# A change to a kernel

A Trainium2 kernel in raw Bass. Each change is traced through the code before it is run; then its result is given, and at the end why.

## The inputs

From the reference program:

~~~python
kernel_name = 'mk_prb_d2_jaxref_r8_7fa0b8'
~~~

The reference program's inputs, by name, type and shape:

~~~text
L0_attn_x: float32 [8, 512, 128]
L0_attn_Wk: float32 [128, 128]
L0_attn_Wq: float32 [128, 128]
L0_attn_Wv: float32 [128, 128]
L0_attn_Wo: float32 [128, 128]
L0_attn_bo: float32 [128]
L0_attn_kln_w: float32 [8]
L0_attn_kln_b: float32 [8]
L0_attn_qln_w: float32 [8]
L0_attn_qln_b: float32 [8]
L0_ffn_norm_gamma: float32 [128]
L0_ffn_slot_norm_gamma: float32 [128]
L0_ffn_slot_embeds: float32 [8, 64, 128]
L0_ffn_w1: float32 [8, 128, 512]
L0_ffn_b1: float32 [8, 512]
L0_ffn_w2: float32 [8, 512, 128]
L0_ffn_b2: float32 [8, 128]
L1_attn_w_q12: float32 [128, 256]
L1_attn_w_k12: float32 [128, 256]
L1_attn_w_v: float32 [128, 128]
L1_attn_lambda_q1: float32 [128]
L1_attn_lambda_k1: float32 [128]
L1_attn_lambda_q2: float32 [128]
L1_attn_lambda_k2: float32 [128]
L1_ffn_ln1_weight: float32 [128]
L1_ffn_ln1_bias: float32 [128]
L1_ffn_ln2_weight: float32 [128]
L1_ffn_ln2_bias: float32 [128]
L1_ffn_qkv_weight: float32 [256, 128]
L1_ffn_proj_weight: float32 [128, 128]
L1_ffn_router_weight: float32 [128, 8]
L1_ffn_moe_w1: float32 [8, 128, 512]
L1_ffn_moe_w2: float32 [8, 512, 128]
~~~

## The kernel

This version passes the check below. Parts that the changes do not touch are left out, as marked.

~~~python
from contextlib import ExitStack
import concourse.bass as bass
from concourse import mybir
ALU = mybir.AluOpType
ACT = mybir.ActivationFunctionType
F32 = mybir.dt.float32
F32R = mybir.dt.float32r
BF16 = mybir.dt.bfloat16
I32 = mybir.dt.int32
X = mybir.AxisListType.X
P = 128
B, T, D = 8, 512, 128
NT = T // P
TILES = B * NT
H, HD = 16, 8
ES, EXP, SLOTS = 512, 8, 64
HID = 512
NJ = HID // P
EPS = 1e-5
NEG = -1.0e30
PT_AT = (0, T, 2 * T - P, 3 * T - 3 * P)
KV, S1 = 8, 8
CHUNK = 8
PAIRS = TILES // 2
A_TURN_BANKS = (0, 1, 6, 7)
RW = D + 2
# ... lines 27 to 42 stand in the diff
NG = H // G
PART_AT = ((slice(0, 3), slice(3, 6, 2), 4), (slice(2, 5), slice(1, 6, 4), 0))
# ... lines 45 to 50 stand in the diff
        for time, item in times:
            if time < ahead:
                time += length
                self.early.add(item)
            items.append((time, item))
        self.order = [item for _, item in sorted(items)]
# ... lines 57 to 63 stand in the diff
        item = (kind, g % self.period, i)
        length = len(self.streams[stream])
        back = ahead + g // self.period - (item in self.early)
        n = self.streams[stream].index(item) + 1 if back else self.place(stream, it, item)
        return it * length + ((2 + back) * length + n)
    def place_before(self, stream, item, step, first, last=False):
        names = self.streams[stream]
        n = names.index(item)
        if first:
            earlier = [x for x in names[n % step:n:step] if x in self.early]
            return (earlier[-1], False) if earlier else (None, False)
        here = [x for x in names[n % step:n:step] if not (last and x in self.early)]
        if here:
            return here[-1], False
        return names[-1 - (len(names) - 1 - n) % step], True
    def value(self, stream, it, item, earlier):
        length = len(self.streams[stream])
        n = self.streams[stream].index(item) + 1 if earlier else self.place(stream, it, item)
        return it * length + ((1 if earlier else 2) * length + n)
class Skip:
    def __init__(self, rounds, eng, sem, stream, times=1):
        self.eng, self.sem, self.names, self.times = eng, sem, rounds.streams[stream], times
        self.early = rounds.early
        self.past(-len(self.names))
    def past(self, given):
# ... lines 89 to 91 left out
        if n > given:
            if given > 0:
                self.eng.wait_ge(self.sem, self.times * (len(self.names) + given))
            self.eng.sem_inc(self.sem, self.times * (n - given))
    def after(self, item):
        self.past(self.names.index(item) + 1)
AHEAD = 16.5
PG = 2 * NG
# ... lines 100 to 104 left out
def item_times():
    for g in range(PG):
        for kind, times in OF_GROUP.items():
            for i, time in enumerate(times):
# ... lines 109 to 112 left out
    for b in range(PG // NG):
        for kind, times in OF_BATCH.items():
            for n, time in enumerate(times):
                yield 8 * NG * b + time, (kind, b, n)
B_ROUNDS = Rounds(item_times(), AHEAD, PG, 8 * PG, {
# ... lines 118 to 124 left out
def first_round():
    times = [(time, item) for time, item in item_times() if time < AHEAD]
    times += [(OUT_FROM + OUT_STEP * n, ("out", n // NT, n % NT)) for n in range(TILES)]
    return [item for _, item in sorted(times)]
# ... lines 129 to 147 left out
def c_item_times():
    for b in range(2):
        for kind, times in OF_ROUTER.items():
            for u, time in enumerate(times):
# ... lines 152 to 219 left out
class Plan:
    def __init__(self, times, streams):
        times = list(times)
        self.order = [item for _, item in sorted(times)]
        self.act_order = [item for _, item in sorted((time + EXP_LATER * (item[0] == "s"), item) for time, item in times)]
# ... lines 225 to 241 left out
def build(nc, x_in, wqkv_in, wo_in, bo_in, qlnw_in, qlnb_in, klnw_in, klnb_in, gam_in, sgam_in, slots_in,
# ... lines 243 to 245 left out
    with ctx:
# ... lines 247 to 395 left out
        pr_ = D1("pr", [P, NT, T])
# ... lines 397 to 457 left out
        @block.sync
        def _(sp):
            for c in range(4):
                sp.dma_start(x[:, 8 * c:8 * c + 8, :], x_in[8 * c * P:(8 * c + 8) * P, :].rearrange(
                    "(i p) d -> p i d", p=P)).then_inc(s_x[c], 16)
            sp.dma_start(wo[:], wo_in).then_inc(s_w, 16)
            sp.dma_start(bo[:], bo_in.partition_broadcast(P)).then_inc(s_w, 16)
            sp.dma_start(b1[:], b1_in).then_inc(s_w, 16)
            sp.dma_start(b2[:], b2_in).then_inc(s_w, 16)
            def expert_weights(pr, par):
                sp.dma_start(w1[:, par, :], w1_in[bass.ds(pr * (2 * P) + par * P, P), :]).then_inc(C_w[par], 16)
                sp.dma_start(w2[:, par, :, :], w2_in[bass.ds(pr * (2 * HID) + par * HID, HID), :].rearrange(
                    "(j p) d -> p j d", p=P)).then_inc(C_w[par], 16)
            expert_weights(0, 0)
            expert_weights(0, 1)
            def store_comb(hb):
                for par in range(2):
# ... lines 475 to 484 stand in the diff
            for par in range(2):
                sp.wait_ge(C_cw[par], 16 * (B // 2) + 16)
            def stage_comb(b):
                if b >= 2:
                    sp.wait_ge(C_op, NT * (b - 1))
                sp.dma_start(cst[:, b % 2, :, :].rearrange("p m n -> p (m n)"), comb_dram[b]).then_inc(C_st[b % 2], 16)
            for b in range(2):
                stage_comb(b)
            key_skips = [Skip(B_ROUNDS, sp, B_kp[g], f"K{g}", 32) for g in range(NG)]
            sp.wait_ge(B_kz, 1)
            def spread_keys(it, first, last=False):
                skips = key_skips
                for item in b_items(first, last):
                    kind, g, n = item
                    if kind == "out" and n == NT - 1 and g + 2 < B:
                        stage_comb(g + 2)
                    if kind != "K":
                        continue
                    sp.wait_ge(B_me, B_ROUNDS.passed("misc", it, item in EARLY, kind, g, 0))
                    for r in range(2):
                        rows = slice(QL * r, QL * r + QL)
                        sp.dma_start(kp[rows, g % NG, :, r, :], kt_[rows, g % 2]).then_inc(B_kp[g % NG], 16)
# ... lines 507 to 513 stand in the diff
                sp.wait_ge(B_kp[g], 32 * (2 * (B // 2 + 2) - 1))
            sp.sem_inc(B_end, 1)
            sp.wait_ge(B_end, 5)
            sp.dma_start(lnc[:], lnc_in).then_inc(D_ln, 16)
            sp.dma_start(wqkv1[:], wqkv1_in).then_inc(D_ln, 16)
            sp.dma_start(wqk[:, 0:2 * D], wq12_in).then_inc(D_in, 16)
            sp.dma_start(wqk[:, 2 * D:4 * D], wk12_in).then_inc(D_in, 16)
            sp.dma_start(wv[:], wv_in).then_inc(D_in, 16)
            for n in range(4):
                sp.dma_start(lam[:, n, :], lams_in[n, :].partition_broadcast(P)).then_inc(D_in, 16)
            sp.dma_start(wproj[:], wproj_in).then_inc(D_in, 16)
            sp.dma_start(wr[:], wr_in).then_inc(D_in, 16)
            sp.wait_ge(D_z, 1)
            for e in range(EXP):
                sp.dma_start(rows_dram[e * CAP:(e + 1) * CAP, :].rearrange("(p n) d -> p n d", p=P),
                             zeros[:].unsqueeze(1).broadcast_to([P, CAP // P, RW])).then_inc(D_z, 16)
            for k in range(2):
                sp.dma_start(y_dram[k * B * T:(k + 1) * B * T, :].rearrange("(p n) d -> p n d", p=P),
                             zeros[:, 0:D].unsqueeze(1).broadcast_to([P, TILES, D])).then_inc(D_z, 16)
            for k in range(2):
                sp.dma_start(y_late[k][:, :].rearrange("(p n) d -> p n d", p=P),
                             zeros[:, 0:D].unsqueeze(1).broadcast_to([P, TILES, D])).then_inc(D_z, 16)
            sp.wait_ge(F_var, 1)
            def load_weights(pr, par):
                sp.dma_start(gw1[:, par, :], mw1_in[bass.ds(pr * (2 * P) + par * P, P), :]).then_inc(G_w[par], 16)
                sp.dma_start(gw2[:, par, :, :], mw2_in[bass.ds(pr * (2 * HID) + par * HID, HID), :].rearrange(
                    "(j p) d -> p j d", p=P)).then_inc(G_w[par], 16)
            def load_rows(pr, par):
                sp.dma_start(xe[:, par, :, :], rows_dram[bass.ds(pr * (2 * CAP) + par * CAP, CAP), :].rearrange(
                    "(p n) d -> p n d", p=P)).then_inc(G_x[par], 16)
            for par in range(2):
                load_weights(0, par)
            sp.wait_ge(F_sc, 16 * 2 * TILES)
# ... lines 547 to 553 stand in the diff
                    load_rows(pr, par)
                    sp.wait_ge(G_yp, G_ROUNDS.passed("y", pr - 1, False, "y", par, 2))
                    load_weights(pr, par)
                    sp.wait_ge(G_zs[par], pr * (16 * CT))
                    sp.sem_inc(G_zf, 1)
            for par in range(2):
                sp.wait_ge(G_zs[par], 16 * CT * (EXP // 2 - 1))
            for b in range(B):
                for k in range(2):
                    sp.dma_start(xs[:, b, k, :, 0:D], y_dram[(k * B + b) * T:(k * B + b + 1) * T, :].rearrange(
                        "(t p) d -> p t d", p=P)).then_inc(G_bk[b // 2], 16)
            sp.wait_ge(G_zs[0], 16 * CT * (EXP // 2))
            for c in range(B // 2):
                sp.dma_start(y[:, 2 * c * NT:(2 * c + 2) * NT, :], y_late[0][2 * c * T:(2 * c + 2) * T, :].rearrange(
                    "(t p) d -> p t d", p=P)).then_inc(G_bs[c], 16)
            for b in range(B):
                sp.wait_ge(G_xr, b + 1)
                sp.dma_start(out[b * T:(b + 1) * T, :].rearrange("(i p) d -> p i d", p=P),
# ... lines 572 to 574 left out
        def _(pool):
# ... lines 576 to 612 left out
            def pool_round(it, first, last=False):
# ... lines 614 to 621 left out
                def normed(item, n, padded, ready):
# ... lines 623 to 626 left out
                    if step == 0:
                        pool.wait_ge(B_mf, B_ROUNDS.passed("misc", it, ahead, "KZ"[1 - n], NG * b + NG - 1 - PG, 0))
# ... lines 629 to 652 left out
                for item in b_items(first, last):
# ... lines 654 to 662 left out
                        if first:
                            skips.after(item)
                    elif kind == "nk":
                        normed(item, 1, ks, B_ks)
                    elif kind == "nq":
                        normed(item, 0, qs, B_qs)
                    elif kind == "nv":
                        pool.wait_ge(B_pv, B_ROUNDS.passed("pv", it, ahead, "pv", NG * b + NG - 1 - PG, NT - 1))
                        pool.sem_inc(turns, 1)
                        i0 = (it + ahead) * (2 * NT) + b * NT
                        for t in range(NT):
                            ins = g.tensor_copy(vp[:, b, t, :].rearrange("p (h s) -> p h s", s=SL)[:, :, 0:HD],
                                                qkv[:, bass.ds(i0 + t, 1), 2 * D:3 * D].squeeze(1)
                                                .rearrange("p (h c) -> p h c", c=HD))
                        ins.then_inc(B_v, 1)
                    else:
                        if first:
                            pool.wait_ge(C_os, NT * (b + 1) + 4)
# ... lines 681 to 690 stand in the diff
            own.link(g.memset(zeros[:], 0.0))
            g.iota(zeros[:, D:D + 1].bitcast(I32), pattern=[[0, 1]], base=2 * B * T, channel_multiplier=0).then_inc(D_z, 1)
            own.link(g.memset(sc[:], NEG))
            pool.wait_ge(D_in, 16 * 9)
            g.tensor_scalar(wqk[:, 0:2 * D], wqk[:, 0:2 * D], DSCALE, 0.0, ALU.mult, ALU.add).then_inc(D_wq, 1)
            g.memset(tri[:], 1.0)
            own.link(g.memset(ones[:], 1.0))
            g.affine_select(out=tri[:], in_=tri[:], compare_op=ALU.is_gt, fill=0.0, base=0, pattern=[[1, P]],
                            channel_multiplier=-1).then_inc(F_const, 1)
            g.iota(desc[:], pattern=[[-1, EXP]], base=EXP, channel_multiplier=0,
                   allow_small_or_imprecise_dtypes=True).then_inc(F_const, 1)
            g.iota(first_row[:], pattern=[[CAP, EXP]], base=0, channel_multiplier=0,
                   allow_small_or_imprecise_dtypes=True).then_inc(F_const, 1)
            for k in range(2):
                g.iota(ids[:, k, :], pattern=[[P, TILES]], base=k * B * T, channel_multiplier=1).then_inc(F_const, 1)
            def group_products(k, n):
                j, par = divmod(k, 2)
                s_ = SEEN[par][n]
# ... lines 709 to 768 left out
            for e in range(EXP):
                pr, par = divmod(e, 2)
                pool.wait_ge(G_x[par], pr * 16 + 16)
# ... lines 772 to 785 left out
                for c, (n0, n) in enumerate(CHUNKS):
                    pool.wait_ge(G_ys, G_ROUNDS.passed("y", pr, False, "y", par, c))
# ... lines 788 to 793 left out
        def _(dve):
# ... lines 795 to 855 left out
            def dve_round_c(it, first, last=False):
                skips = {"g": Skip(C_ROUNDS, dve, C_xg, "g"), "l": Skip(C_ROUNDS, dve, C_mx, "l"),
                         "d": Skip(C_ROUNDS, dve, C_sh, "d"), "s": Skip(C_ROUNDS, dve, C_sd2, "s"), "td": Skip(C_ROUNDS, dve, C_td, "td")} if first else None
                for item in C_ROUNDS.order:
# ... lines 860 to 891 left out
                        wait(C_tp, "turn", "k", b - 1, 0)
                        own.link(v.tensor_reduce(least[:], turned[:].rearrange("p (j t) -> p j t", j=4), X, ALU.max, negate=True))
                        v.tensor_tensor(diag, ident[:].unsqueeze(1).broadcast_to([P, 4, P]),
                                        least[:].unsqueeze(2).broadcast_to([P, 4, P]), ALU.mult).then_inc(C_td, 1)
                    elif kind == "d":
                        wait(C_ta, "ta", "k", b, 0)
                        wait(C_ex, "l", "l", b, u)
                        if u == D_ORDER[0]:
                            wait(C_sp, "s", "s", b - 1, 1)
                        v.tensor_tensor(disp[:, u, :], bank[2 + u][:], below, ALU.add).then_inc(C_sh, 1)
                    else:
                        wait(C_sp, "s", "s", b, u)
                        if u == 0:
                            wait(C_tp, "turn", "z", b - 1, 0)
                        out = bank[6 + u][:, 0:2 * (D + 1)].rearrange("p (j d) -> p j d", d=D + 1)
                        own.link(v.reciprocal(dsums[:, u, :], out[:, :, D]))
                        v.tensor_tensor(sln[:, 2 * u:2 * u + 2, :], out[:, :, 0:D],
                                        dsums[:, u, :].unsqueeze(2).broadcast_to([P, 2, D]), ALU.mult).then_inc(C_sd2, 1)
# ... lines 910 to 919 stand in the diff
            v.reciprocal(crs[:], csum[:, 0:TILES]).then_inc(C_crs, 1)
# ... lines 921 to 927 stand in the diff
                        dve.wait_ge(C_pp, pr * 2 + 2)
                    v.tensor_scalar(pair[:, :, par * SLOTS:(par + 1) * SLOTS],
                                    bank[4 + par][:].rearrange("p (b s) -> p b s", b=B),
                                    b2[:, bass.ds(pr * 2 + par, 1)], None, ALU.add).then_inc(C_es, 1)
            dve.wait_ge(C_crs, 1)
            def add_experts(b, t):
                i = b * NT + t
                dve.wait_ge(C_op, i + 1)
                v.scalar_tensor_tensor(out=x[:, i, :], in0=bank[OUT_BANK[i]][:, 0:D], scalar=crs[:, i:i + 1], in1=x[:, i, :],
                                       op0=ALU.mult, op1=ALU.add).then_inc(C_os, 1)
            def dve_round(it, first, last=False):
                skips = {"q": Skip(B_ROUNDS, dve, B_mx, "q"), "rows": Skip(B_ROUNDS, dve, B_m, "rows")} if first else None
                def max_q(item):
                    _, g, i = item
                    qt, hp = divmod(i, 2)
                    dve.wait_ge(B_s1, B_ROUNDS.passed("q", it, item in EARLY, "q", g, i))
                    v.tensor_reduce(mneg[:, g % 2, qt, 2 * hp:2 * hp + 2], banks2[pair_of_banks(item)][:, :, 0:(qt + 1) * P],
                                    X, ALU.max, negate=True).then_inc(B_mx, 1)
# ... lines 946 to 980 left out
                for item in b_items(first, last):
# ... lines 982 to 993 left out
                        normalise(g)
                    elif kind == "W" and last and g == PG - 1:
                        deviations_of(FIRST_BATCHES, 1)
                        residual(g, stats=False)
                    elif kind == "W":
                        residual(g)
            FIRST_BATCHES, LAST_BATCH = slice(0, TILES - NT), slice(TILES - NT, TILES)
            def variances_of(tiles):
                v.tensor_copy(sd[:, tiles], st[:, tiles, 1]).then_inc(D_var, 1)
            def deviations_of(tiles, n):
                if tiles == FIRST_BATCHES:
                    variances_of(tiles)
                dve.wait_ge(D_sd, n)
                own.link(v.reciprocal(rstd[:, tiles], sd[:, tiles]))
                own.link(v.tensor_tensor(var2[:, tiles], rstd[:, tiles], rstd[:, tiles], ALU.mult))
                v.tensor_tensor(var2[:, tiles], var2[:, tiles], st[:, tiles, 1], ALU.mult).then_inc(D_var, 1)
            def second_deviations_of(tiles, n):
# ... lines 1011 to 1020 stand in the diff
            second_deviations_of(FIRST_BATCHES, 2)
            def last_batch_stats():
                for t in range(NT):
                    ins = v.bn_stats(bn6[:, t, :], x[:, TILES - NT + t, :])
                own.link(ins)
                for t in range(NT):
                    ins = v.bn_aggr(st[:, TILES - NT + t, :], bn6[:, t, :])
                own.link(ins)
                variances_of(LAST_BATCH)
            y4 = y[:].rearrange("p (b t) d -> p b t d", t=NT)
            rst24 = rst2[:].rearrange("p (b t) -> p b t", t=NT)
            def centred(q):
                b0, t0 = 2 * (q % 4), 2 * (q // 4)
                for i in (b0 * NT + t0, b0 * NT + t0 + 1, (b0 + 1) * NT + t0, (b0 + 1) * NT + t0 + 1):
                    ins = v.tensor_scalar(y[:, i, :], x[:, i, :], st[:, i, 0:1], rstd[:, i:i + 1], ALU.subtract, ALU.mult)
                own.link(ins)
            def norm_rows(q):
                b0, t0 = 2 * (q % 4), 2 * (q // 4)
# ... lines 1039 to 1228 left out
            def dve_round_g(it, first, last=False):
                skips = {"t": Skip(G_ROUNDS, dve, G_ts, "t"), "y": Skip(G_ROUNDS, dve, G_ys, "y")} if first else None
                for item in G_ROUNDS.order:
# ... lines 1232 to 1245 left out
                            own.link(v.tensor_copy(w1h[:, e, :], gw1[:, e, :]))
                            own.link(v.tensor_tensor(w1l[:, e, :], gw1[:, e, :], w1h[:, e, :].bitcast(F32), ALU.subtract))
                        cols = slice(n0 * P, (n0 + n) * P)
                        own.link(v.tensor_copy(xh[:, e, cols], xe_c))
                        v.tensor_tensor(xl[:, e, cols], xe_c, xh[:, e, cols].bitcast(F32), ALU.subtract).then_inc(G_ts, 1)
                        dve.wait_ge(G_ts, G_ROUNDS.passed("t", it, ahead, "t", e, c))
                    else:
                        dve.wait_ge(G_yp, G_ROUNDS.passed("y", it, ahead, "y", e, c))
                        if c == 0:
                            dve.wait_ge(G_zf, it * 2 + (e + 1))
                            dve.wait_ge(G_id, it * 2 + (e + 1))
                        v.tensor_tensor(yo[:, e, n0:n0 + n, :], bank[4 + (3 * e + c) % 2][:, 0:n * D].rearrange(
                            "p (n d) -> p n d", d=D), she[:, e, n0:n0 + n].unsqueeze(2).broadcast_to([P, n, D]),
                            ALU.mult).then_inc(G_ys, 1)
                    if first:
                        skips[kind].after(item)
                    if last and item == ("t", 1, 2):
                        dve.wait_ge(F_xo, 1)
# ... lines 1264 to 1273 stand in the diff
            for b in range(B):
                dve.wait_ge(G_bs[b // 2], 16)
                ins = v.tensor_tensor(x[:, rows_of(b), :], x[:, rows_of(b), :], y[:, rows_of(b), :], ALU.add)
            own.link(ins)
            for b in range(B):
                dve.wait_ge(G_bl[b], 16)
                v.tensor_tensor(x[:, rows_of(b), :], x[:, rows_of(b), :], od[:, rows_of(b), :], ALU.add).then_inc(G_xr, 1)
        @block.scalar
        def _(act):
            a = nc.scalar
            own = Chain(act, act_own)
            act.dma_start(wqkv[:], wqkv_in).then_inc(A_win, 16)
            act.dma_start(gam[:], gam_in.partition_broadcast(P)).then_inc(C_in, 16)
            act.dma_start(sgam[:], sgam_in.partition_broadcast(P)).then_inc(C_in, 16)
            act.dma_start(se[:], slots_in.rearrange("(i p) d -> p i d", p=P)).then_inc(C_in, 16)
            act.wait_ge(s_const, 2)
            def turned(pair):
                act.wait_ge(A_xTp, pair + 1)
# ... lines 1292 to 1323 left out
            def act_round_c(it, first, last=False):
                skips = {"l": Skip(C_ROUNDS, act, C_ex, "l"), "d": Skip(C_ROUNDS, act, C_dx, "d"),
                         "ta": Skip(C_ROUNDS, act, C_ta, "ta")} if first else None
                for item in C_ROUNDS.order:
# ... lines 1328 to 1338 left out
                        elif kind == "k":
                            wait(C_sh, "d", "d", b - 1, D_ORDER[-1])
                            a.copy(below, src).then_inc(C_ta, 1)
                        elif kind == "z":
                            a.copy(slotsT[:, bass.ds((it + ahead) * 2 + b, 1), :].squeeze(1), src).then_inc(C_ta, 1)
                        else:
                            if u == U_ORDER[0]:
                                act.wait_ge(C_cw[b], it * 16 + 16 * (1 + ahead))
                            a.copy(comb[:, b, :, u * P:(u + 1) * P], src.rearrange("p (m n) -> p m n", m=4)
                                   ).then_inc(C_ta, 1)
                    elif kind == "l":
                        wait(C_mx, "l", "l", b, u)
                        wait(C_tp, "turn", "u", b - 1, u)
                        a.activation(ec[:, u, :], bank[2 + u][:], ACT.Exp, bias=nmax[:, u:u + 1],
                                     accum_out=csum[:, bass.ds((it + ahead) * (2 * NT) + b * NT + u, 1)]).then_inc(C_ex, 1)
                    else:
                        wait(C_sh, "d", "d", b, u)
                        a.activation(disp[:, u, :], disp[:, u, :], ACT.Exp).then_inc(C_dx, 1)
# ... lines 1357 to 1363 stand in the diff
            a.activation(rst8[:], rst8[:], ACT.Sqrt, bias=eps[:, 0:1], scale=1.0 / HD).then_inc(A_sd, 1)
            for n, w in enumerate((qlnw_in, klnw_in, qlnb_in, klnb_in)):
# ... lines 1366 to 1372 stand in the diff
                        act.wait_ge(C_hp, at(pr, par, NJ, j + 1))
                        a.activation(hT[:, j, :], bank[j][:], ACT.Gelu,
                                     bias=b1[:, bass.ds(pr * (2 * NJ) + (par * NJ + j), 1)]).then_inc(C_hs, 1)
                for q in range(2):
                    act.wait_ge(C_pp, pr * 2 + (q + 1) + 2)
                    a.copy(eo[:, 4 * q:4 * q + 4, bass.ds(pr, 1), :].squeeze(2),
                           bank[6 + q][:].rearrange("p (b d) -> p b d", b=4)).then_inc(C_ps, 1)
            act.wait_ge(C_ps, 8 + 2)
            def act_round(it, first, last=False):
                skips = {n: Skip(B_ROUNDS, act, s_, n) for n, s_ in (("k", B_ex), ("ot", B_ot), ("misc", B_me))} if first else None
                def turned(item, dst):
                    kind, g, _ = item
                    act.wait_ge(B_mf, B_ROUNDS.passed("misc", it, item in EARLY, kind, g, 0))
                    if kind == "K":
                        act.wait_ge(B_kp[(g - 2) % NG], 32 * B_ROUNDS.passed(f"K{(g - 2) % NG}", it, item in EARLY, "K", g - 2, 0))
                    a.copy(dst, bank[6][:] if kind == "A" else bank[6][:].bitcast(BF16)).then_inc(B_me, 1)
                def expo(item):
                    _, g, i = item
# ... lines 1391 to 1397 left out
                    _, g, kt = item
                    act.wait_ge(B_pv, B_ROUNDS.passed("pv", it, item in EARLY, "pv", g, kt))
                    a.copy(ot[:, g % 2, :], bank[7][:]).then_inc(B_ot, 1)
                for item in b_items(first, last):
                    kind, g, i = item
                    if kind == "k":
                        if first and g == 0 and i == 0:
                            act.wait_ge(C_os, TILES + 4)
                        expo(item)
                        if first:
                            skips["k"].after(item)
                    elif kind == "pv" and i == NT - 1:
                        out_T(item)
                        if first:
                            skips["ot"].after(item)
                    elif kind in ("K", "Q", "Z", "A"):
                        turned(item, {"K": kt_[:, g % 2].rearrange("p a t -> p (a t)"), "Q": qt1[:, g % 2].rearrange("p a t -> p (a t)"),
                                      "Z": qt2[:, g % 2].rearrange("p a t -> p (a t)"), "A": aT[:]}[kind])
# ... lines 1416 to 1422 stand in the diff
            a.activation(root[:], eps[:], ACT.Sqrt)
            for n, tiles in enumerate((slice(0, TILES - NT), slice(TILES - NT, TILES))):
                act.wait_ge(D_var, 2 * n + 1)
                a.activation(sd[:, tiles], sd[:, tiles], ACT.Sqrt, bias=eps[:, 0:1]).then_inc(D_sd, 1)
                act.wait_ge(D_var, 2 * n + 2)
                a.activation(var2[:, tiles], var2[:, tiles], ACT.Sqrt, bias=eps[:, 0:1]).then_inc(D_sd, 1)
            act.wait_ge(B_end, 5)
            act.wait_ge(D_ln, 16 * 2)
            def turned(item):
                kind, a_, m = item
                src = misc_bank(D_PLAN.nth("misc", *item))
                act.wait_ge(D_mf, D_PLAN.nth("full", *item))
                if kind == "L":
                    if a_ >= 2:
                        act.wait_ge(D_mf, D_PLAN.nth("full", "Q", a_ - 2, 1))
                    ins = a.activation(lyT[:, a_ % 2, :], src, ACT.Identity, scale=lnc[:, 0:1], bias=lnc[:, 1:2])
                elif kind == "Q":
                    i = (2 * (a_ % 4) + m) * NT + 2 * (a_ // 4)
# ... lines 1441 to 1514 left out
                elif kind == "d":
                    act.wait_ge(F_d, a_ + 1)
                    gap = e2[:, a_ * 2 * NT:(a_ + 1) * 2 * NT]
                    a.activation(gap, gap, ACT.Exp).then_inc(F_e, 1)
            act.wait_ge(D_sq, B)
            a.activation(oms[:], oms[:], ACT.Sqrt, bias=eps[:, 0:1], scale=1.0 / D).then_inc(D_rms, 1)
            def act_round_g(it, first):
                if first:
                    Skip(G_ROUNDS, act, G_hs, "h", NJ)
                    return
                for item in G_ROUNDS.order:
                    kind, e, c = item
                    if kind != "h":
                        continue
                    n = CHUNKS[c][1] * P
                    act.wait_ge(G_yp, G_ROUNDS.passed("y", it, False, "y", (3 * e + c - 2) // 3, (c - 2) % 3))
                    for m in range(NJ):
# ... lines 1532 to 1538 stand in the diff
                act.dma_start(od[:, b * NT:(b + 1) * NT, :], y_late[1][b * T:(b + 1) * T, :].rearrange(
                    "(t p) d -> p t d", p=P)).then_inc(G_bl[b], 16)
        @block.tensor
        def _(pe):
            t_ = nc.tensor
            pe.wait_ge(s_const, 2)
            def turn(pair):
                if pair % (CHUNK // 2) == 0:
                    pe.wait_ge(s_x[pair // (CHUNK // 2)], 16)
                if pair >= 4:
                    pe.wait_ge(A_xTs, pair - 3)
                for i in range(2):
                    ins = t_.transpose(bank[A_TURN_BANKS[pair % 4]][:, i * P:(i + 1) * P], x[:, 2 * pair + i, :], ident[:])
                ins.then_inc(A_xTp, 1)
            turn(0)
            turn(1)
            pe.wait_ge(s_const, 3)
            pe.wait_ge(A_wc, 1)
# ... lines 1557 to 1574 left out
            def pe_round_c(it, first, last=False):
                skips = {"turn": Skip(C_ROUNDS, pe, C_tp, "turn"), "l": Skip(C_ROUNDS, pe, C_lg, "l"),
                         "s": Skip(C_ROUNDS, pe, C_sp, "s")} if first else None
                for item in C_ROUNDS.order:
# ... lines 1579 to 1606 left out
                            ins = t_.matmul(dst[:], ones_c[:], diag.rearrange("p j d -> p (j d)"), start=True, stop=True)
                        for n, blk in enumerate(blocks):
                            ins = t_.transpose(dst[:, n * P:(n + 1) * P], blk, ident[:])
                        ins.then_inc(C_tp, 1)
                    elif kind == "l":
                        wait(C_sh, "d", "d", b - 1, u)
                        if u == 0:
                            wait(C_ta, "ta", "x", b, 0)
                        t_.matmul(bank[2 + u][:], xgT[:, b, u * P:(u + 1) * P], snT[:], start=True, stop=True).then_inc(C_lg, 1)
                    else:
                        wait(C_dx, "d", "d", b, D_ORDER[-1])
                        wait(C_sd2, "s", "s", b - 1, u)
                        for j in range(2):
                            for t in range(NT):
                                ins = t_.matmul(bank[6 + u][:, j * (D + 1):(j + 1) * (D + 1)],
                                                disp[:, t, (2 * u + j) * P:(2 * u + j + 1) * P], xg1[:, b, t, :],
                                                start=(t == 0), stop=(t == NT - 1))
                        ins.then_inc(C_sp, 1)
# ... lines 1625 to 1631 stand in the diff
            pe.wait_ge(C_ta, c_total("ta"))
            skips = {n: Skip(B_ROUNDS, pe, s_, n) for n, s_ in (("q", B_s1), ("k", B_s2), ("pv", B_pv), ("misc", B_mf))}
# ... lines 1634 to 1640 stand in the diff
                    for j in range(NJ):
                        pe.wait_ge(C_hs, at(pr, par, NJ, j + 1))
                        t_.matmul(bank[j][:], w1[:, par, j * P:(j + 1) * P], slotsT[:, :, bass.ds(e, SLOTS)],
                                  start=True, stop=True).then_inc(C_hp, 1)
                    pe.wait_ge(C_es, at(pr, par, 1, 1))
                    for j in range(NJ):
                        pe.wait_ge(C_hs, at(pr, par, NJ, j + 1) + 4)
                        ins = t_.matmul(bank[4 + par][:], w2[:, par, j, :], hT[:, j, :], start=(j == 0),
                                        stop=(j == NJ - 1))
                    ins.then_inc(C_ep, 1)
                pe.wait_ge(C_es, pr * 2 + 4)
                for bb in range(B):
                    if bb % 4 == 0:
                        pe.wait_ge(C_ps, pr * 2 + (bb // 4 + 1))
                    ins = t_.transpose(bank[6 + bb // 4][:, (bb % 4) * P:(bb % 4 + 1) * P], pair[:, bb, :], ident[:])
                    if bb % 4 == 3:
                        ins.then_inc(C_pp, 1)
            pe.wait_ge(C_ps, 8 + 2)
# ... lines 1659 to 1675 left out
            def pe_round(it, first, last=False):
# ... lines 1677 to 1757 left out
                            ins = t_.transpose(dst, blocks[t], ident[:])
                    ins.then_inc(B_mf, 1)
                for item in b_items(first, last):
                    kind, g, i = item
                    if kind in ("m", "nk", "nq", "nv", "nb"):
                        continue
                    if kind == "out":
                        sum_experts(g, i)
                        continue
                    if kind == "q":
                        scores_q(item)
                    elif kind == "k":
                        scores_k(item)
                    elif kind == "pv":
                        weigh_values(item)
                    else:
                        through_bank_6(item)
                    if first:
# ... lines 1776 to 1782 stand in the diff
            pe.wait_ge(D_ln, 16 * 2)
            def through_misc(item):
                kind, a_, m = item
                n = D_PLAN.nth("misc", *item)
                dst = misc_bank(n)
                old = D_PLAN.back("misc", item, 3)
                if old and old[0] in D_BY_ACT:
                    pe.wait_ge(D_ma, D_PLAN.nth("act", *old))
                elif old:
                    pe.wait_ge(D_md, D_PLAN.nth("dve", *old))
                if kind == "L":
                    pe.wait_ge(D_ly, a_ + 1)
                    for t in range(NT):
                        ins = t_.transpose(dst[:, t * P:(t + 1) * P], ly[:, a_ % 4, t, :], ident[:])
                elif kind == "Q":
                    pe.wait_ge(D_ma, D_PLAN.nth("act", "L", a_, 0))
                    for t in range(2):
                        k = (2 * m + t) * P
# ... lines 1801 to 1880 left out
            def pe_round_g(it, first, last=False):
# ... lines 1882 to 1885 left out
                for item in G_ROUNDS.order:
# ... lines 1887 to 1902 left out
                            skip.after(item)
                    elif kind == "h":
                        if c == 0:
                            pe.wait_ge(G_w[e], it * 32 + 32)
                        pe.wait_ge(G_ts, G_ROUNDS.passed("t", it, False, "t", e, c))
                        e1, c1 = (3 * e + c - 1) // 3, (c - 1) % 3
                        for m in range(NJ):
                            pe.wait_ge(G_hs, NJ * G_ROUNDS.passed("h", it, False, "h", e1, c1) - (NJ - 1 - m))
                            for i, (w_, x_) in enumerate(((w1h, xh), (w1l, xh), (w1h, xl))):
                                ins = t_.matmul(bank[m][:, 0:n * P], w_[:, e, m * P:(m + 1) * P],
                                                x_[:, e, n0 * P:(n0 + n) * P], start=(i == 0), stop=(i == 2))
                            ins.then_inc(G_hp, 1)
                    else:
                        pe.wait_ge(G_ys, G_ROUNDS.passed("y", it, False, "y", (3 * e + c - 2) // 3, (c - 2) % 3))
                        pe.wait_ge(G_hs, NJ * G_ROUNDS.passed("h", it, False, "h", e, c))
                        for t in range(n):
                            for m in range(NJ):
                                ins = t_.matmul(bank[4 + alt][:, t * D:(t + 1) * D], gh[:, alt, m, t * P:(t + 1) * P],
# ... lines 1921 to 1927 stand in the diff
    import numpy as np
    a = {k: np.asarray(v) for k, v in i.items()}
    c = np.ascontiguousarray
    q1 = a["L1_ffn_qkv_weight"].reshape(KV, 4, HD, D)
    q1 = c(np.concatenate([q1[:, 0].reshape(-1, D), q1[:, 1].reshape(-1, D), q1[:, 2].reshape(-1, D),
                           q1[:, 3].reshape(-1, D)]).T)
    pj = a["L1_ffn_proj_weight"].T.reshape(KV, 2, HD, D).transpose(1, 0, 2, 3).reshape(D, D)
    return {
        "x_in": a["L0_attn_x"].reshape(B * T, D),
        "wqkv_in": c(np.concatenate([a["L0_attn_Wq"], a["L0_attn_Wk"], a["L0_attn_Wv"]], 1)),
        "wo_in": a["L0_attn_Wo"], "bo_in": a["L0_attn_bo"],
        "qlnw_in": a["L0_attn_qln_w"], "qlnb_in": a["L0_attn_qln_b"],
        "klnw_in": a["L0_attn_kln_w"], "klnb_in": a["L0_attn_kln_b"],
        "gam_in": a["L0_ffn_norm_gamma"], "sgam_in": a["L0_ffn_slot_norm_gamma"],
        "slots_in": a["L0_ffn_slot_embeds"].reshape(ES, D),
        "w1_in": a["L0_ffn_w1"].reshape(EXP * D, HID),
        "b1_in": c(a["L0_ffn_b1"].reshape(EXP * NJ, P).T), "w2_in": a["L0_ffn_w2"].reshape(EXP * HID, D),
        "b2_in": c(a["L0_ffn_b2"].T),
# ... lines 1946 to 1965 left out
~~~

## The check

Each version is built for the chip and then run in the instruction-level simulator with its race detector on. The run must end, and the outputs must be finite and agree with the reference within bounds. A version can fail by a data race, a semaphore race, a deadlock, NaN or inf, wrong values, a read of memory that it has not written, or a refusal by the build. The simulator fills memory that was never written with NaN and refuses most reads of bytes that still belong to an earlier tile.

## Change 1, to the kernel above

~~~diff
--- before.py
+++ after.py
@@ -27,16 +27,11 @@
 CAP = 1280
 class Chain:
     def __init__(self, eng, sem):
-        self.eng, self.sem, self.start, self.n, self.it, self.per = eng, sem, 0, 0, 0, 0
-    def loop(self, it, per):
-        self.start, self.n, self.it, self.per = self.start + self.n, 0, it, per
-    def end_loop(self, times):
-        assert self.n == self.per, (self.n, self.per)
-        self.start, self.n, self.it, self.per = self.start + times * self.per, 0, 0, 0
+        self.eng, self.sem, self.n = eng, sem, 0
     def link(self, ins):
         self.n += 1
         ins.then_inc(self.sem, 1)
-        self.eng.wait_ge(self.sem, self.it * self.per + (self.start + self.n))
+        self.eng.wait_ge(self.sem, self.n)
 def at(half, par, per, n):
     return half * (2 * per) + (par * per + n)
 G = 4
@@ -45,6 +40,7 @@
 MAX_AT = 6 * HD
 SL = 32
 QL = 64
+LAST_ROUND = B // 2 - 1
 class Rounds:
     def __init__(self, times, ahead, period, length, streams):
         items, self.early, self.period = [], set(), period
@@ -57,7 +53,7 @@
         self.streams = {name: [x for x in self.order if belongs(x)] for name, belongs in streams.items()}
     def place(self, stream, it, item):
         names = self.streams[stream]
-        if isinstance(it, int) and it >= 0:
+        if it == LAST_ROUND:
             names = [x for x in names if x not in self.early]
         return names.index(item) + 1
     def passed(self, stream, it, ahead, kind, g, i):
@@ -475,10 +471,10 @@
                     sp.wait_ge(C_ta, C_ROUNDS.passed("ta", hb, False, "u", par, U_ORDER[-1]))
                     sp.dma_start(comb_dram[bass.ds(hb * 2 + par, 1)].squeeze(0),
                                  comb[:, par, :, :].rearrange("p m n -> p (m n)")).then_inc(C_cw[par], 16)
-            with sp.Fori(0, B // 2 - 1) as hb:
+            for hb in range(B // 2 - 1):
                 store_comb(hb)
             store_comb(B // 2 - 1)
-            with sp.Fori(1, EXP // 2) as pr:
+            for pr in range(1, EXP // 2):
                 for par in range(2):
                     sp.wait_ge(C_ep, at(pr, par, 1, 0))
                     expert_weights(pr, par)
@@ -507,7 +503,7 @@
                     if first:
                         skips[g % NG].after(item)
             spread_keys(-1, True)
-            with sp.Fori(0, B // 2 - 1) as it:
+            for it in range(B // 2 - 1):
                 spread_keys(it, False)
             spread_keys(B // 2 - 1, False, True)
             for g in range(NG):
@@ -547,7 +543,7 @@
             for par in range(2):
                 load_rows(0, par)
             sp.sem_inc(G_zf, 2)
-            with sp.Fori(1, EXP // 2) as pr:
+            for pr in range(1, EXP // 2):
                 for par in range(2):
                     sp.wait_ge(G_tp, G_ROUNDS.passed("t", pr - 1, False, "t", par, 2))
                     sp.wait_ge(G_id, at(pr, par, 1, 0) - 1)
@@ -681,10 +677,8 @@
                         xb = x[:, bass.ds((it + ahead) * (2 * NT) + b * NT, NT), :]
                         g.tensor_tensor(xb, xb, bo[:].unsqueeze(1).broadcast_to([P, NT, D]), ALU.add).then_inc(B_bo, 1)
             pool_round(-1, True)
-            with pool.Fori(0, B // 2 - 1) as it:
-                own.loop(it, 2 * 2 * 6)
+            for it in range(B // 2 - 1):
                 pool_round(it, False)
-            own.end_loop(B // 2 - 1)
             pool_round(B // 2 - 1, False, True)
             pool.sem_inc(B_end, 1)
             pool.wait_ge(B_end, 5)
@@ -910,10 +904,8 @@
                     if first:
                         skips["td" if kind == "e" else kind].after(item)
             dve_round_c(-1, True)
-            with dve.Fori(0, B // 2 - 1) as it:
-                own.loop(it, 2 * (1 + 1 + 2))
+            for it in range(B // 2 - 1):
                 dve_round_c(it, False)
-            own.end_loop(B // 2 - 1)
             dve_round_c(B // 2 - 1, False, True)
             dve.wait_ge(A_sd, 1)
             dve.wait_ge(C_ex, c_total("l"))
@@ -921,7 +913,7 @@
             v.reciprocal(rst8[:], rst8[:]).then_inc(A_done, 1)
             dve.wait_ge(s_w, 16 * 4)
             dve.sem_inc(C_pp, 2)
-            with dve.Fori(0, EXP // 2) as pr:
+            for pr in range(EXP // 2):
                 for par in range(2):
                     dve.wait_ge(C_ep, at(pr, par, 1, 1) + 1)
                     if par == 0:
@@ -1011,10 +1003,8 @@
                 dve.wait_ge(D_sd, n)
                 own.link(v.reciprocal(rst2[:, tiles], var2[:, tiles]))
             dve_round(-1, True)
-            with dve.Fori(0, B // 2 - 1) as it:
-                own.loop(it, PG * 3 + 2 * 4)
+            for it in range(B // 2 - 1):
                 dve_round(it, False)
-            own.end_loop(B // 2 - 1)
             dve_round(B // 2 - 1, False, True)
             dve.sem_inc(B_end, 1)
             dve.wait_ge(B_end, 5)
@@ -1264,10 +1254,8 @@
                         for b in range(BESIDE_LAST):
                             add_earlier(b)
             dve_round_g(-1, True)
-            with dve.Fori(0, EXP // 2 - 1) as it:
-                own.loop(it, 2 * (2 * 3 + 2))
+            for it in range(EXP // 2 - 1):
                 dve_round_g(it, False)
-            own.end_loop(EXP // 2 - 1)
             dve_round_g(EXP // 2 - 1, False, True)
             for b in range(BESIDE_LAST, B):
                 add_earlier(b)
@@ -1357,7 +1345,7 @@
                     if first:
                         skips["ta" if kind in "xukz" else kind].after(item)
             act_round_c(-1, True)
-            with act.Fori(0, B // 2 - 1) as it:
+            for it in range(B // 2 - 1):
                 act_round_c(it, False)
             act_round_c(B // 2 - 1, False, True)
             act.wait_ge(A_ss, TILES)
@@ -1366,7 +1354,7 @@
                 act.dma_start(ln8[:, n, :], w.partition_broadcast(P)).then_inc(B_in, 16)
             act.wait_ge(s_w, 16 * 4)
             act.sem_inc(C_ep, 1)
-            with act.Fori(0, EXP // 2) as pr:
+            for pr in range(EXP // 2):
                 for par in range(2):
                     act.wait_ge(C_ep, at(pr, par, 1, 1))
                     for j in range(NJ):
@@ -1416,7 +1404,7 @@
                         if first:
                             skips["misc"].after(item)
             act_round(-1, True)
-            with act.Fori(0, B // 2 - 1) as it:
+            for it in range(B // 2 - 1):
                 act_round(it, False)
             act_round(B // 2 - 1, False, True)
             act.sem_inc(B_end, 1)
@@ -1532,7 +1520,7 @@
                         act.wait_ge(G_hp, NJ * G_ROUNDS.passed("h", it, False, "h", e, c) - (NJ - 1 - m))
                         a.activation(gh[:, (3 * e + c) % 2, m, 0:n], bank[m][:, 0:n], ACT.Gelu).then_inc(G_hs, 1)
             act_round_g(-1, True)
-            with act.Fori(0, EXP // 2) as it:
+            for it in range(EXP // 2):
                 act_round_g(it, False)
             act.wait_ge(G_zs[1], 16 * CT * (EXP // 2))
             for b in range(B):
@@ -1625,7 +1613,7 @@
                     if first:
                         skips["turn" if kind in "xuekz" else kind].after(item)
             pe_round_c(-1, True)
-            with pe.Fori(0, B // 2 - 1) as it:
+            for it in range(B // 2 - 1):
                 pe_round_c(it, False)
             pe_round_c(B // 2 - 1, False, True)
             pe.wait_ge(C_ex, c_total("l"))
@@ -1634,7 +1622,7 @@
             pe.sem_inc(C_hs, 4)
             pe.sem_inc(C_es, 2)
             pe.sem_inc(C_ps, 2)
-            with pe.Fori(0, EXP // 2) as pr:
+            for pr in range(EXP // 2):
                 for par in range(2):
                     e = pr * (2 * SLOTS) + par * SLOTS
                     pe.wait_ge(C_w[par], pr * 32 + 32)
@@ -1776,7 +1764,7 @@
                         skips["misc" if kind in "KQZOAW" else kind].after(item)
             pe.wait_ge(B_const, 1)
             pe_round(-1, True)
-            with pe.Fori(0, B // 2 - 1) as it:
+            for it in range(B // 2 - 1):
                 pe_round(it, False)
             pe_round(B // 2 - 1, False, True)
             pe.sem_inc(B_end, 1)
@@ -1921,7 +1909,7 @@
                                                 gw2[:, e, m, :], start=(m == 0), stop=(m == NJ - 1))
                         ins.then_inc(G_yp, 1)
             pe_round_g(-1, True)
-            with pe.Fori(0, EXP // 2 - 1) as it:
+            for it in range(EXP // 2 - 1):
                 pe_round_g(it, False)
             pe_round_g(EXP // 2 - 1, False, True)
 def host_args(i):
~~~

### Trace

1. The hunks, in order.
- `Chain`: drops `loop`, `end_loop`, `start`, `it` and `per`. `link` now waits for `self.n`. It touches the own-engine semaphores of pool and DVE.
- `LAST_ROUND = B // 2 - 1` = 3 is a new module constant.
- `Rounds.place`: the filter condition changes from `isinstance(it, int) and it >= 0` to `it == LAST_ROUND`.
- sync: `store_comb` loop 0..2, expert weights 1..3, `spread_keys` 0..2, G weights and rows 1..3. These touch C_cw, C_w, B_kp, G_w, G_x, G_zf.
- pool: B rounds 0..2, chain calls removed.
- DVE: C rounds 0..2, expert loop 0..3, B rounds 0..2, G rounds 0..2, chain calls removed.
- ACT: C rounds 0..2, expert loop 0..3, B rounds 0..2, G loop 0..3.
- PE: C rounds 0..2, expert loop 0..3, B rounds 0..2, G rounds 0..2.
No tile, bank or shape changes.

2. Chain arithmetic. The old `loop(it, per)` folds `n` into `start`, and `link` waits for `it*per + start + n`. Let S links precede the pool loop, with per = 2*2*6 = 24. The old waits are S+1..S+24 at it=0, S+25..S+48 at it=1, and S+49..S+72 at it=2; `end_loop(3)` then sets start to S+72. The new counter keeps running: trip 0 starts at S+1, trip 1 at S+25 if a trip makes exactly 24 links, and the last round at S+73. The old assertion `self.n == self.per` guarantees that count per trip, because the same body was traced once with `first` and `last` false. The same holds for DVE: C with 2*(1+1+2) = 8, B with 8*3+8 = 32, G with 2*(6+2) = 16, three trips each. Does a trip's link count depend on `it`? The printed bodies branch on `first`, `last`, `kind`, `g` and `u`, not on the number of the round. Every wait keeps its value. Each `link` also still follows its own increment, so no wait exceeds what has been issued on that engine.

3. Could something else read the removed fields `start`, `it` or `per`? The printed uses are `own.link(...)` and the `loop`/`end_loop` calls, all of which the diff removes. The pool, DVE and ACT bodies are partly left out, and their lines are not guessed at.

4. `place` for the B and C rounds. Round -1: the old condition is false because it is negative; the new one is false too. Rounds 0..2: `it` was a loop value and not a Python int, so nothing was filtered; with ints 0, 1, 2 the new condition filters nothing. Round 3: both filter. Had the old condition stayed, rounds 0..2 would now be filtered and the waits would fall short; the new test prevents that.

5. `passed` with numbers. For a stream of length L, the value is `it*L + (2+back)*L + n`. Take a non-early item in round 1 with back 0: L + 2L + index+1, as before. For an early item used without ahead, back = -1 and n = index+1 without `place`: in round 3 that is 3L + L + n, a full round-2 position, which is right since round 2 ran its early items. For back = 1 `place` is bypassed too. With ahead set on an early item back is 0, so `place` is called with it = -1..2, unfiltered, and the index exists. In round 3 early items are not issued (`last`), so `names.index` does not look up a removed one. `value` has the same structure.

6. sync's `store_comb(hb)`: `passed("ta", hb, False, "u", par, ...)` for hb 0..2 is unfiltered, and for hb 3 filtered, as before. The DRAM index `bass.ds(hb*2+par, 1)` gives 0..5, then 6 and 7. C_cw[par] receives one 16 per hb, four in all, and these were four before.

7. One place where the filter does change: ACT's G loop covers `range(EXP // 2)` = 0..3. At it=3 the loop value used to be unfiltered; now it equals LAST_ROUND and is filtered. The calls are `G_ROUNDS.passed("y", it, False, "y", ...)` and `passed("h", it, False, "h", e, c)`. Does "h" or "y" contain early items?
- For "h", `act_round_g(-1, True)` makes only the `Skip` and returns with no activation, so an early "h" would never be done ahead. The body then executes every "h" in each of the four trips.
- For "y", DVE waits `G_zf` for `it * 2 + (e + 1)` with no `ahead` term; in round -1 an early y would give a nonpositive wait. PE's "y" branch likewise passes False throughout and indexes `G_hs` by `it` alone.
- PE's round 3 was already an int and filtered, waiting on `NJ * passed("h", 3, ...)`, which paired with ACT's unfiltered increments.
Early G items are thus the "t" ones. Filtering "h" and "y" removes nothing, and ACT's waits at it=3 keep their values.

8. Other G calls with integers. sync uses `passed("t", pr - 1, ...)` with pr 1..3, so it = 0, 1, 2: unfiltered, as the loop value was. This matters because "t" has early items; pr-1 never reaches 3. Pool's `G_ROUNDS.passed("y", pr, False, "y", par, c)` had ints 0..3 filtered before and now filters only at 3; with no early "y" both agree. EXP//2-1 = 3 equals B//2-1 = 3, so one constant serves all three sets of rounds. `c_total` is not printed; if it asks for the last round, it = 3 filters as before.

9. Expert loops, first trip: PE waits `C_w[0] >= 32`, then `C_hs >= at(0,0,4,1)` = 1, met by `sem_inc(C_hs, 4)`. ACT waits `C_hp >= 1`, DVE `C_ep >= at(0,0,1,1)+1` = 2, covered by ACT's `sem_inc(C_ep, 1)` plus PE's first. Middle, pr=2, par=1: `C_hs >= at(2,1,4,1)` = 16+4+1 = 21. Last, pr=3, par=1, j=3: 24+4+4 = 32 and then 36 with +4; ACT gives 8*4 = 32 plus 4. sync from pr=1: `C_ep >= at(1,0,1,0)` = 2, i.e. the first expert done.

10. Operands with ints: `slotsT[:, :, bass.ds(e, SLOTS)]` reaches e = 448, ending at 512; `b1` reaches 31 of 32 columns; `b2` 7 of 8; `eo` 3. `.squeeze` acts on a length-1 `ds`, which the static rounds already did with `slotsT[:, bass.ds(...), :].squeeze(1)`. Weights at pr=3, par=1 start at 7*128 = 896, ending at 1024 rows: in bounds.

11. Did the loop edges carry any ordering that is now lost? The loops were per engine, with no `wait_ge` or drain in their headers. The Trainium skill says consecutive same-engine Vector work needs a semaphore for a read after write; those waits are the `own.link` and stage waits in the bodies, which remain. Transitions -1→0 and 2→3 were already straight-line with the same formulas, except in ACT's G loop, which covered 0..3. For the expert loops pr→pr+1 is guarded by C_hs, C_es, C_ps, C_pp, C_ep and C_w. Does code length matter? The skill gives instruction fetch as a cost in time, not a limit on correctness.

12. Weighing. No wait value, increment or address differs from the rolled version. The riskiest place is ACT's G loop at it=3, where the filter newly applies; it closes on `Skip(G_ROUNDS, act, G_hs, "h", NJ)` followed by `return` and on DVE's `it * 2 + (e + 1)`. What remains is an unseen line that may use the old `Chain` fields or a non-int `it`. The forecast is that the version passes.

Verdict before the run: it passes the check (chance of passing: 95 in 100).

### Result

The version passed the check. It also gave the right result on a Trainium2 chip.

## Why change 1 passed

A near version deadlocked:

~~~text
DeadlockException: Deadlock detected!
simulate(): machine quiescent with 6 timeline(s) still parked — deadlock:
  Core 0: DVE waits for an instruction of its own.
  Core 0: DVE is stuck at I-2374 (TensorTensor, kernel.py:909): dve_own (Sem107) is 31 and must be >= 39. DVE I-2377 (TensorReduce, kernel.py:894) would add 1, but comes 2 instructions after this wait, on the same engine; 477 more instructions would add to it.
  Core 0: PE is stuck at I-7968 (EventSemaphore, just before kernel.py:1608): C_turned_dve (Sem136) is 6 and must be >= 7. DVE I-2379 (TensorTensor, kernel.py:895) would add 1, but comes 3 instructions after I-2374, where DVE is stuck; 4 more instructions would add to it.
[cut]
~~~

From that version to this one:

~~~diff
--- before.py
+++ after.py
@@ -28,14 +28,9 @@
 class Chain:
     def __init__(self, eng, sem):
-        self.eng, self.sem, self.start, self.n, self.it, self.per = eng, sem, 0, 0, 0, 0
-    def loop(self, it, per):
-        self.start, self.n, self.it, self.per = self.start + self.n, 0, it, per
-    def end_loop(self, times):
-        assert self.n == self.per, (self.n, self.per)
-        self.start, self.n, self.it, self.per = self.start + times * self.per, 0, 0, 0
+        self.eng, self.sem, self.n = eng, sem, 0
     def link(self, ins):
         self.n += 1
         ins.then_inc(self.sem, 1)
-        self.eng.wait_ge(self.sem, self.it * self.per + (self.start + self.n))
+        self.eng.wait_ge(self.sem, self.n)
 def at(half, par, per, n):
     return half * (2 * per) + (par * per + n)
@@ -684,7 +679,5 @@
             pool_round(-1, True)
             for it in range(B // 2 - 1):
-                own.loop(it, 2 * 2 * 6)
                 pool_round(it, False)
-            own.end_loop(B // 2 - 1)
             pool_round(B // 2 - 1, False, True)
             pool.sem_inc(B_end, 1)
@@ -913,7 +906,5 @@
             dve_round_c(-1, True)
             for it in range(B // 2 - 1):
-                own.loop(it, 2 * (1 + 1 + 2))
                 dve_round_c(it, False)
-            own.end_loop(B // 2 - 1)
             dve_round_c(B // 2 - 1, False, True)
             dve.wait_ge(A_sd, 1)
@@ -1014,7 +1005,5 @@
             dve_round(-1, True)
             for it in range(B // 2 - 1):
-                own.loop(it, PG * 3 + 2 * 4)
                 dve_round(it, False)
-            own.end_loop(B // 2 - 1)
             dve_round(B // 2 - 1, False, True)
             dve.sem_inc(B_end, 1)
@@ -1267,7 +1256,5 @@
             dve_round_g(-1, True)
             for it in range(EXP // 2 - 1):
-                own.loop(it, 2 * (2 * 3 + 2))
                 dve_round_g(it, False)
-            own.end_loop(EXP // 2 - 1)
             dve_round_g(EXP // 2 - 1, False, True)
             for b in range(BESIDE_LAST, B):
~~~

The easiest break is the own-engine count. `loop` adds both `self.n` to `start` and `it * self.per` to the wait. That is right when the loop body is written once, because `it` then supplies the earlier trips. In an unrolled loop `self.n` already carries those trips, so keeping both counts them twice.

The near version kept `own.loop(it, 2 * (1 + 1 + 2))` under `for it in range(B // 2 - 1)`. With S links before the loop, trip 1 should wait from S+9, but it waits from S+17, which is 8 too high. The message shows that gap: `dve_own` is 31 and "must be >= 39". The next increment sits behind the wait on DVE itself, and PE then parks on `C_turned_dve`.

In this version `link` does `self.n += 1`, `then_inc(self.sem, 1)` and `wait_ge(self.sem, self.n)`, so each wait equals the increments issued so far. The deciding rule comes from the code, and the message confirms it: a wait on an engine's own counter must not exceed the increments placed before it.

The near diff does not touch `LAST_ROUND`. It keeps the integer rounds 0 to 2 unfiltered. Dropping it alone was not run.

The trace in hindsight. The forecast was right. Step 2 decided it: its S+25 and S+49 starts are exactly what a running counter gives, though it did not spell out the double count.

Step 4 is incomplete where it says that under the old condition "the waits would fall short". An early item used ahead in rounds 0 to 2 has `back` 0, so `place` would look it up in a list that no longer holds it, and `names.index` would raise an error while the kernel is built.

Step 6 is false: "C_cw[par] receives one 16 per hb, four in all". Four stores give 64, but sync waits for `16 * (B // 2) + 16` = 80, so a fifth 16 comes from a line not printed. The change does not alter that.

Step 7 infers that no "h" or "y" item is early, and step 8 that "t" items are; the times behind `G_ROUNDS` are left out. Step 11 says of the loops "no `wait_ge` or drain in their headers"; how `Fori` lowers is not printed, so that was a guess. The pass settles these doubts for the simulator, and the chip gave the right result in its run.

To carry over. When a runtime loop is unrolled in Python, recount every wait formula that adds `it * per`: a counter kept at trace time already includes the earlier trips. Also check any `isinstance(it, int)` test that told the static rounds from the looped ones.
